# First version of the fused four-layer graph network kernel: a hand-synchronised five-engine software pipeline over 256 graph-passes

A Trainium2 kernel in raw Bass, reviewed for correctness before it was run.

## The reference

~~~python
import numpy as np
import jax
import jax.numpy as jnp
def _softmax(x, axis=-1):
    return jax.nn.softmax(x, axis=axis)
def _gelu(x):
    return jax.nn.gelu(x, approximate=True)
def _silu(x):
    return jax.nn.silu(x)
def _sigmoid(x):
    return jax.nn.sigmoid(x)
def _layernorm(x, axis=-1, eps=1e-05):
    m = jnp.mean(x, axis=axis, keepdims=True)
    v = jnp.var(x, axis=axis, keepdims=True)
    return (x - m) / jnp.sqrt(v + eps)
def _scatter_add(tgt, idx, src, axis=0):
    return tgt.at[idx].add(src)
def _segment_sum(src, seg, n):
    return jax.ops.segment_sum(src, seg, n)
kernel_name = 'mk_adj_resnorm_d4_adj_r2_2f43be'
def setup_inputs(seed: int=0):
    np.random.seed(seed)
    _w = jnp.asarray
    def _rec_inputs():
        import jax
        import jax.numpy as jnp
        _gk = jax.random.key(seed)
        x = -0.0001538 + 1 * jax.random.normal(jax.random.fold_in(_gk, 1), (128, 128, 384), jnp.float32)
        _a = jax.random.bernoulli(jax.random.fold_in(_gk, 2), 0.125, (128, 128, 128))
        _a = jnp.logical_or(_a, jnp.swapaxes(_a, -1, -2))
        _a = jnp.logical_or(_a, jnp.eye(128, dtype=bool))
        adj = _a
        return (x, adj)
    x, adj = _rec_inputs()
    def _L0_gnn_setup():
        import jax, jax.numpy as jnp
        import numpy as np
        B, S, H = (4, 1024, 384)
        NUM_HEADS = 6
        HEAD_SIZE = H // NUM_HEADS
        NEG = -9000000000000000.0
        def _heads(x):
            b, s, _ = x.shape
            return x.reshape(b, s, NUM_HEADS, HEAD_SIZE).transpose(0, 2, 1, 3)
        key = jax.random.key(seed)
        ks = jax.random.split(key, 10)
        seq_inputs = jax.random.normal(ks[0], (B, S, H), dtype=jnp.float32)
        gm = jax.random.randint(ks[1], (B, S, S), 0, 2) > 0
        graph_mask = gm | jnp.eye(S, dtype=bool)[None]
        sc = 1.0 / np.sqrt(H)
        Wq = jax.random.normal(ks[2], (H, H), dtype=jnp.float32) * sc
        bq = jnp.zeros((H,), dtype=jnp.float32)
        Wk = jax.random.normal(ks[3], (H, H), dtype=jnp.float32) * sc
        bk = jnp.zeros((H,), dtype=jnp.float32)
        Wv = jax.random.normal(ks[4], (H, H), dtype=jnp.float32) * sc
        bv = jnp.zeros((H,), dtype=jnp.float32)
        Wf = jax.random.normal(ks[5], (H, H), dtype=jnp.float32) * sc
        bf = jnp.zeros((H,), dtype=jnp.float32)
        return {'seq_inputs': seq_inputs, 'Wq': Wq, 'bq': bq, 'Wk': Wk, 'bk': bk, 'Wv': Wv, 'bv': bv, 'Wf': Wf, 'bf': bf, 'graph_mask': graph_mask}
    _L0_gnn_all = _L0_gnn_setup()
    _L0_gnn_in = {k: v for k, v in _L0_gnn_all.items() if k in ('Wq', 'bq', 'Wk', 'bk', 'Wv', 'bv', 'Wf', 'bf')}
    del _L0_gnn_all
    def _L1_gnn_setup():
        import jax, jax.numpy as jnp
        import numpy as np
        ATT_HEAD = 12
        IN_DIM = 384
        OUT_DIM = IN_DIM // ATT_HEAD
        LEAKY_ALPHA = 0.2
        B, N = (8, 256)
        key = jax.random.key(seed)
        ks = jax.random.split(key, 8)
        feat_in = jax.random.normal(ks[0], (B, N, IN_DIM), dtype=jnp.float32)
        adj = jax.random.randint(ks[1], (B, N, N), 0, 2) > 0
        lim_W = float(np.sqrt(6.0 / (IN_DIM + OUT_DIM)))
        W = jax.random.uniform(ks[2], (ATT_HEAD, IN_DIM, OUT_DIM), minval=-lim_W, maxval=lim_W, dtype=jnp.float32)
        b = jnp.zeros((OUT_DIM,), dtype=jnp.float32)
        lim_w = float(np.sqrt(6.0 / (OUT_DIM + 1)))
        w_src = jax.random.uniform(ks[3], (ATT_HEAD, OUT_DIM, 1), minval=-lim_w, maxval=lim_w, dtype=jnp.float32)
        w_dst = jax.random.uniform(ks[4], (ATT_HEAD, OUT_DIM, 1), minval=-lim_w, maxval=lim_w, dtype=jnp.float32)
        std_H = float(np.sqrt(2.0 / (IN_DIM + IN_DIM)))
        H_w = jax.random.normal(ks[5], (IN_DIM, IN_DIM), dtype=jnp.float32) * std_H
        H_b = jax.random.normal(ks[6], (IN_DIM,), dtype=jnp.float32) * 0.01
        return {'feat_in': feat_in, 'adj': adj, 'W': W, 'b': b, 'w_src': w_src, 'w_dst': w_dst, 'H_w': H_w, 'H_b': H_b}
    _L1_gnn_all = _L1_gnn_setup()
    _L1_gnn_in = {k: v for k, v in _L1_gnn_all.items() if k in ('W', 'b', 'w_src', 'w_dst', 'H_w', 'H_b')}
    del _L1_gnn_all
    def _L2_gnn_setup():
        import jax, jax.numpy as jnp
        import numpy as np
        B, S, H = (4, 1024, 384)
        NUM_HEADS = 6
        HEAD_SIZE = H // NUM_HEADS
        NEG = -9000000000000000.0
        def _heads(x):
            b, s, _ = x.shape
            return x.reshape(b, s, NUM_HEADS, HEAD_SIZE).transpose(0, 2, 1, 3)
        key = jax.random.key(seed)
        ks = jax.random.split(key, 10)
        seq_inputs = jax.random.normal(ks[0], (B, S, H), dtype=jnp.float32)
        gm = jax.random.randint(ks[1], (B, S, S), 0, 2) > 0
        graph_mask = gm | jnp.eye(S, dtype=bool)[None]
        sc = 1.0 / np.sqrt(H)
        Wq = jax.random.normal(ks[2], (H, H), dtype=jnp.float32) * sc
        bq = jnp.zeros((H,), dtype=jnp.float32)
        Wk = jax.random.normal(ks[3], (H, H), dtype=jnp.float32) * sc
        bk = jnp.zeros((H,), dtype=jnp.float32)
        Wv = jax.random.normal(ks[4], (H, H), dtype=jnp.float32) * sc
        bv = jnp.zeros((H,), dtype=jnp.float32)
        Wf = jax.random.normal(ks[5], (H, H), dtype=jnp.float32) * sc
        bf = jnp.zeros((H,), dtype=jnp.float32)
        return {'seq_inputs': seq_inputs, 'Wq': Wq, 'bq': bq, 'Wk': Wk, 'bk': bk, 'Wv': Wv, 'bv': bv, 'Wf': Wf, 'bf': bf, 'graph_mask': graph_mask}
    _L2_gnn_all = _L2_gnn_setup()
    _L2_gnn_in = {k: v for k, v in _L2_gnn_all.items() if k in ('Wq', 'bq', 'Wk', 'bk', 'Wv', 'bv', 'Wf', 'bf')}
    del _L2_gnn_all
    def _L3_gnn_setup():
        import jax, jax.numpy as jnp
        import numpy as np
        ATT_HEAD = 12
        IN_DIM = 384
        OUT_DIM = IN_DIM // ATT_HEAD
        LEAKY_ALPHA = 0.2
        B, N = (8, 256)
        key = jax.random.key(seed)
        ks = jax.random.split(key, 8)
        feat_in = jax.random.normal(ks[0], (B, N, IN_DIM), dtype=jnp.float32)
        adj = jax.random.randint(ks[1], (B, N, N), 0, 2) > 0
        lim_W = float(np.sqrt(6.0 / (IN_DIM + OUT_DIM)))
        W = jax.random.uniform(ks[2], (ATT_HEAD, IN_DIM, OUT_DIM), minval=-lim_W, maxval=lim_W, dtype=jnp.float32)
        b = jnp.zeros((OUT_DIM,), dtype=jnp.float32)
        lim_w = float(np.sqrt(6.0 / (OUT_DIM + 1)))
        w_src = jax.random.uniform(ks[3], (ATT_HEAD, OUT_DIM, 1), minval=-lim_w, maxval=lim_w, dtype=jnp.float32)
        w_dst = jax.random.uniform(ks[4], (ATT_HEAD, OUT_DIM, 1), minval=-lim_w, maxval=lim_w, dtype=jnp.float32)
        std_H = float(np.sqrt(2.0 / (IN_DIM + IN_DIM)))
        H_w = jax.random.normal(ks[5], (IN_DIM, IN_DIM), dtype=jnp.float32) * std_H
        H_b = jax.random.normal(ks[6], (IN_DIM,), dtype=jnp.float32) * 0.01
        return {'feat_in': feat_in, 'adj': adj, 'W': W, 'b': b, 'w_src': w_src, 'w_dst': w_dst, 'H_w': H_w, 'H_b': H_b}
    _L3_gnn_all = _L3_gnn_setup()
    _L3_gnn_in = {k: v for k, v in _L3_gnn_all.items() if k in ('W', 'b', 'w_src', 'w_dst', 'H_w', 'H_b')}
    del _L3_gnn_all
    return {'x': x, 'adj': adj, 'L0_gnn_Wq': _L0_gnn_in['Wq'], 'L0_gnn_bq': _L0_gnn_in['bq'], 'L0_gnn_Wk': _L0_gnn_in['Wk'], 'L0_gnn_bk': _L0_gnn_in['bk'], 'L0_gnn_Wv': _L0_gnn_in['Wv'], 'L0_gnn_bv': _L0_gnn_in['bv'], 'L0_gnn_Wf': _L0_gnn_in['Wf'], 'L0_gnn_bf': _L0_gnn_in['bf'], 'L1_gnn_W': _L1_gnn_in['W'], 'L1_gnn_b': _L1_gnn_in['b'], 'L1_gnn_w_src': _L1_gnn_in['w_src'], 'L1_gnn_w_dst': _L1_gnn_in['w_dst'], 'L1_gnn_H_w': _L1_gnn_in['H_w'], 'L1_gnn_H_b': _L1_gnn_in['H_b'], 'L2_gnn_Wq': _L2_gnn_in['Wq'], 'L2_gnn_bq': _L2_gnn_in['bq'], 'L2_gnn_Wk': _L2_gnn_in['Wk'], 'L2_gnn_bk': _L2_gnn_in['bk'], 'L2_gnn_Wv': _L2_gnn_in['Wv'], 'L2_gnn_bv': _L2_gnn_in['bv'], 'L2_gnn_Wf': _L2_gnn_in['Wf'], 'L2_gnn_bf': _L2_gnn_in['bf'], 'L3_gnn_W': _L3_gnn_in['W'], 'L3_gnn_b': _L3_gnn_in['b'], 'L3_gnn_w_src': _L3_gnn_in['w_src'], 'L3_gnn_w_dst': _L3_gnn_in['w_dst'], 'L3_gnn_H_w': _L3_gnn_in['H_w'], 'L3_gnn_H_b': _L3_gnn_in['H_b']}
def reference(x, adj, L0_gnn_Wq, L0_gnn_bq, L0_gnn_Wk, L0_gnn_bk, L0_gnn_Wv, L0_gnn_bv, L0_gnn_Wf, L0_gnn_bf, L1_gnn_W, L1_gnn_b, L1_gnn_w_src, L1_gnn_w_dst, L1_gnn_H_w, L1_gnn_H_b, L2_gnn_Wq, L2_gnn_bq, L2_gnn_Wk, L2_gnn_bk, L2_gnn_Wv, L2_gnn_bv, L2_gnn_Wf, L2_gnn_bf, L3_gnn_W, L3_gnn_b, L3_gnn_w_src, L3_gnn_w_dst, L3_gnn_H_w, L3_gnn_H_b):
    import jax
    import jax.numpy as jnp
    def _L0_gnn_ref(seq_inputs, Wq, bq, Wk, bk, Wv, bv, Wf, bf, graph_mask):
        import jax, jax.numpy as jnp
        import numpy as np
        B, S, H = (4, 1024, 384)
        NUM_HEADS = 6
        HEAD_SIZE = H // NUM_HEADS
        NEG = -9000000000000000.0
        def _heads(x):
            b, s, _ = x.shape
            return x.reshape(b, s, NUM_HEADS, HEAD_SIZE).transpose(0, 2, 1, 3)
        q = _heads(seq_inputs @ Wq + bq)
        k = _heads(seq_inputs @ Wk + bk)
        v = _heads(seq_inputs @ Wv + bv)
        scores = jnp.einsum('bhqd,bhkd->bhqk', q, k) / np.sqrt(HEAD_SIZE)
        bias = jnp.where(graph_mask, 0.0, NEG)[:, None]
        probs = jax.nn.softmax(scores + bias, axis=-1)
        ctx = jnp.einsum('bhqk,bhkd->bhqd', probs, v)
        ctx = ctx.transpose(0, 2, 1, 3).reshape(seq_inputs.shape[0], seq_inputs.shape[1], H)
        return ctx @ Wf + bf
    def _L1_gnn_ref(feat_in, adj, W, b, w_src, w_dst, H_w, H_b):
        import jax, jax.numpy as jnp
        import numpy as np
        ATT_HEAD = 12
        IN_DIM = 384
        OUT_DIM = IN_DIM // ATT_HEAD
        LEAKY_ALPHA = 0.2
        B, N = (8, 256)
        h = jnp.einsum('bnd,ade->bane', feat_in, W)
        th = jnp.tanh(h)
        attn_src = jnp.einsum('bane,aeo->bano', th, w_src)
        attn_dst = jnp.einsum('bane,aeo->bano', th, w_dst)
        attn = attn_src + jnp.swapaxes(attn_dst, 2, 3)
        attn = jnp.where(attn >= 0, attn, LEAKY_ALPHA * attn)
        mask = ~adj[:, None, :, :]
        attn = jnp.where(mask, jnp.float32(-999.0), attn)
        attn = jax.nn.softmax(attn, axis=-1)
        feat_out = jnp.einsum('banm,bame->bane', attn, h) + b
        feat_out = jnp.swapaxes(feat_out, 1, 2).reshape(feat_in.shape[0], feat_in.shape[1], -1)
        feat_out = jax.nn.elu(feat_out)
        gate = jax.nn.sigmoid(feat_in @ H_w.T + H_b)
        return gate * feat_out + (1.0 - gate) * feat_in
    def _L2_gnn_ref(seq_inputs, Wq, bq, Wk, bk, Wv, bv, Wf, bf, graph_mask):
        import jax, jax.numpy as jnp
        import numpy as np
        B, S, H = (4, 1024, 384)
        NUM_HEADS = 6
        HEAD_SIZE = H // NUM_HEADS
        NEG = -9000000000000000.0
        def _heads(x):
            b, s, _ = x.shape
            return x.reshape(b, s, NUM_HEADS, HEAD_SIZE).transpose(0, 2, 1, 3)
        q = _heads(seq_inputs @ Wq + bq)
        k = _heads(seq_inputs @ Wk + bk)
        v = _heads(seq_inputs @ Wv + bv)
        scores = jnp.einsum('bhqd,bhkd->bhqk', q, k) / np.sqrt(HEAD_SIZE)
        bias = jnp.where(graph_mask, 0.0, NEG)[:, None]
        probs = jax.nn.softmax(scores + bias, axis=-1)
        ctx = jnp.einsum('bhqk,bhkd->bhqd', probs, v)
        ctx = ctx.transpose(0, 2, 1, 3).reshape(seq_inputs.shape[0], seq_inputs.shape[1], H)
        return ctx @ Wf + bf
    def _L3_gnn_ref(feat_in, adj, W, b, w_src, w_dst, H_w, H_b):
        import jax, jax.numpy as jnp
        import numpy as np
        ATT_HEAD = 12
        IN_DIM = 384
        OUT_DIM = IN_DIM // ATT_HEAD
        LEAKY_ALPHA = 0.2
        B, N = (8, 256)
        h = jnp.einsum('bnd,ade->bane', feat_in, W)
        th = jnp.tanh(h)
        attn_src = jnp.einsum('bane,aeo->bano', th, w_src)
        attn_dst = jnp.einsum('bane,aeo->bano', th, w_dst)
        attn = attn_src + jnp.swapaxes(attn_dst, 2, 3)
        attn = jnp.where(attn >= 0, attn, LEAKY_ALPHA * attn)
        mask = ~adj[:, None, :, :]
        attn = jnp.where(mask, jnp.float32(-999.0), attn)
        attn = jax.nn.softmax(attn, axis=-1)
        feat_out = jnp.einsum('banm,bame->bane', attn, h) + b
        feat_out = jnp.swapaxes(feat_out, 1, 2).reshape(feat_in.shape[0], feat_in.shape[1], -1)
        feat_out = jax.nn.elu(feat_out)
        gate = jax.nn.sigmoid(feat_in @ H_w.T + H_b)
        return gate * feat_out + (1.0 - gate) * feat_in
    x = _layernorm(x + _L0_gnn_ref(x, L0_gnn_Wq, L0_gnn_bq, L0_gnn_Wk, L0_gnn_bk, L0_gnn_Wv, L0_gnn_bv, L0_gnn_Wf, L0_gnn_bf, adj), axis=-1)
    x = _layernorm(x + _L1_gnn_ref(x, adj, L1_gnn_W, L1_gnn_b, L1_gnn_w_src, L1_gnn_w_dst, L1_gnn_H_w, L1_gnn_H_b), axis=-1)
    x = _layernorm(x + _L2_gnn_ref(x, L2_gnn_Wq, L2_gnn_bq, L2_gnn_Wk, L2_gnn_bk, L2_gnn_Wv, L2_gnn_bv, L2_gnn_Wf, L2_gnn_bf, adj), axis=-1)
    x = _layernorm(x + _L3_gnn_ref(x, adj, L3_gnn_W, L3_gnn_b, L3_gnn_w_src, L3_gnn_w_dst, L3_gnn_H_w, L3_gnn_H_b), axis=-1)
    return x
_drawn_inputs = setup_inputs
def setup_inputs(seed=0):
    import zlib
    import numpy as np
    out = dict(_drawn_inputs(seed))
    spreads = {'L0_gnn_bq': (0.0, 0.301),
     'L0_gnn_bk': (0.0, 2.0),
     'L0_gnn_bv': (0.0, 0.1),
     'L0_gnn_bf': (0.0, 0.1),
     'L1_gnn_b': (0.0, 0.1),
     'L2_gnn_bq': (0.0, 0.373),
     'L2_gnn_bk': (0.0, 2.0),
     'L2_gnn_bv': (0.0, 0.1),
     'L2_gnn_bf': (0.0, 0.1),
     'L3_gnn_b': (0.0, 0.308)}
    factors = {'L1_gnn_w_src': 2.867, 'L1_gnn_H_b': 36.103, 'L3_gnn_H_b': 36.849}
    for name, (base, spread) in spreads.items():
        noise = np.random.default_rng([zlib.crc32(name.encode()), seed]).standard_normal(out[name].shape)
        drawn = base * np.exp(spread * noise) if base else spread * noise
        out[name] = jnp.asarray(drawn.astype(out[name].dtype))
    for name, factor in factors.items():
        out[name] = (out[name] * factor).astype(out[name].dtype)
    return out
~~~

## The kernel

A first version; none has passed the check yet.

The kernel runs attention layer, graph-attention layer, attention layer, graph-attention layer over 128 graphs, as two passes of 128 with an intermediate DRAM tensor `mid`. Each period overlaps three stages: attention for graph `u` (A), the projection and gate half of the graph-attention layer for `u-1` (F), and its softmax, aggregation and norm for `u-2` (B). Warm-up, hand-over and drain periods are unrolled in Python, and the steady state is a hardware loop of two periods per trip on every engine. All ordering is by hand-counted semaphores, and the three W PSUM banks are shared between stages.

~~~python
import concourse.bass as bass
from concourse import mybir
from contextlib import ExitStack
NGRAPH = 128
def _consts():
    import numpy as np
    ident = np.eye(128, dtype=np.float32)
    sel = np.zeros((96, 2, 12, 128), np.float32)
    sd = np.zeros((128, 2, 3, 96), np.float32)
    for g in range(3):
        for a in range(12):
            sel[32 * g + a, 0, a, :] = 1.0
            sel[32 * g + 12 + a, 1, a, :] = 1.0
            sd[32 * (a % 4):32 * (a % 4) + 32, 0, a // 4, 32 * g + a] = 1.0
            sd[32 * (a % 4):32 * (a % 4) + 32, 1, a // 4, 32 * g + 12 + a] = 1.0
    return {"c_ident": ident, "c_sel": sel.reshape(96, -1), "c_sd": sd.reshape(128, -1)}
def build(nc, N, I, mid, out):
    f32, bf16, u8 = mybir.dt.float32, mybir.dt.bfloat16, mybir.dt.uint8
    ALU, ACT, AX = mybir.AluOpType, mybir.ActivationFunctionType, mybir.AxisListType
    D, KT = 384, 3
    AH, DH = 6, 64
    GH, DG = 12, 32
    NEG = -9000000000000000.0 * 8.0
    EPS = 1e-5
    U = 2 * N
    ctx = ExitStack()
    with ctx:
        def sb(name, shape, dt=f32):
            return ctx.enter_context(nc.sbuf_tensor(name, shape, dt))
        def sem(name):
            return ctx.enter_context(nc.semaphore(name))
        def sems(name, n):
            return [sem(f"{name}{i}") for i in range(n)]
        Z = ctx.enter_context(nc.psum_tensor("Z", [128, GH * 128], f32))
        S = ctx.enter_context(nc.psum_tensor("S", [128, 1024], f32))
        W = [ctx.enter_context(nc.psum_tensor(f"W{i}", [128, 512], f32)) for i in range(3)]
        Wq, Wk, Wv, Wf, Wg, Wh = [sb(n, [128, 2, KT, D]) for n in ("Wq", "Wk", "Wv", "Wf", "Wg", "Wh")]
        bq, bk = sb("bq", [128, 2, KT]), sb("bk", [128, 2, KT])
        bv, bf, bg, bh = [sb(n, [128, 2, D]) for n in ("bv", "bf", "bg", "bh")]
        wsrc, wdst = sb("wsrc", [128, 2, KT]), sb("wdst", [128, 2, KT])
        Wsd = sb("Wsd", [128, 2, KT, 96])
        sdmask = sb("sdmask", [128, 2, KT, 96])
        sdtmp = sb("sdtmp", [128, 2, KT, 96])
        ident = sb("ident", [128, 128])
        identb = sb("identb", [128, 128], bf16)
        self32 = sb("self32", [96, 2 * GH * 128])
        selb = sb("selb", [96, 2, GH, 128], bf16)
        masked = sb("masked", [128, 1])
        mhalf = sb("mhalf", [128, 1])
        x = sb("x", [128, 2, D])
        adj = sb("adj", [128, 2, 128], u8)
        nota = sb("nota", [128, 2, 128], u8)
        nb = sb("nb", [128, 128], bf16)
        xb = sb("xb", [128, D])
        xT = sb("xT", [128, KT, 128])
        qT, kT = sb("qT", [128, KT, 128]), sb("kT", [128, KT, 128])
        va = sb("va", [128, AH, DH + 1])
        mT = sb("mT", [128, AH])
        pT = sb("pT", [128, AH, 128])
        ptT = sb("ptT", [128, AH, 128])
        rT = sb("rT", [128, AH])
        cn = sb("cn", [128, D])
        cT = sb("cT", [128, KT, 128])
        y0 = sb("y0", [128, D])
        y = sb("y", [128, 2, D])
        st, mv, ve, rs = sb("st", [128, 6]), sb("mv", [128, 2]), sb("ve", [128, 1]), sb("rs", [128, 1])
        yT = sb("yT", [128, KT, 128])
        ha = sb("ha", [128, 2, GH, DG + 1])
        th = sb("th", [128, D])
        gb = sb("gb", [128, D])
        gt = sb("gt", [128, 2, D])
        thT = sb("thT", [128, KT, 128])
        sd = sb("sd", [96, 128], bf16)
        sr = sb("sr", [96, 128])
        sm = sb("sm", [96, 128], bf16)
        zw = sb("zw", [128, GH, 128])
        L = sb("L", [128, GH, 128])
        mG = sb("mG", [128, GH])
        ptG = sb("ptG", [128, GH, 128])
        rG = sb("rG", [128, GH])
        o, om, oe, oq, od = [sb(n, [128, D]) for n in ("o", "om", "oe", "oq", "od")]
        st2, mv2, ve2, rs2 = sb("st2", [128, 6]), sb("mv2", [128, 2]), sb("ve2", [128, 1]), sb("rs2", [128, 1])
        res = sb("res", [128, 2, D])
        s_const, s_w0, s_w1, s_x, s_adj, s_st = (sem(n) for n in ("s_const", "s_w0", "s_w1", "s_x", "s_adj", "s_st"))
        s_w = [s_w0, s_w1]
        s_setup, s_pset = sem("s_setup"), sem("s_pset")
        p_xT, p_q, p_k, p_v, p_s, p_ptT, p_ctx, p_cT, p_f = (sem("p_" + n) for n in "xT q k v s ptT ctx cT f".split())
        p_yT, p_h, p_g, p_thT, p_sd, p_av = (sem("p_" + n) for n in "yT h g thT sd av".split())
        p_z, p_ptG = sems("p_z", 3), sems("p_ptG", 3)
        a_xT, a_expT, a_ptT, a_cT, a_yT, a_th, a_gt, a_thT, a_e = (sem("a_" + n) for n in "xT expT ptT cT yT th gt thT e".split())
        a_w, a_expG, a_ptG = sems("a_w", 3), sems("a_expG", 3), sems("a_ptG", 3)
        d_q, d_k, d_v, d_mT, d_subT, d_rT, d_cn = (sem("d_" + n) for n in "q k v mT subT rT cn".split())
        d_y0, d_st, d_mv, d_ve, d_y = (sem("d_" + n) for n in "y0 st mv ve y".split())
        d_h, d_gb, d_hi, d_r1, d_mid, d_sp1, d_sd = (sem("d_" + n) for n in "h gb hi r1 mid sp1 sd".split())
        d_L, d_pred, d_mG = sems("d_L", 3), sems("d_pred", 3), sems("d_mG", 3)
        d_rG, d_o, d_om, d_oq, d_od, d_ou, d_os, d_st2, d_mv2, d_ve2, d_res = (
            sem("d_" + n) for n in "rG o om oq od ou os st2 mv2 ve2 res".split())
        g_nb, g_xb, g_nota, g_rs, g_rs2 = (sem("g_" + n) for n in "nb xb nota rs rs2".split())
        g_sub = sems("g_sub", 3)
        W0, W1, W2 = W
        S4 = S[:, :].rearrange("p (b c) -> p b c", b=2)[:, :, 0:384].rearrange("p b (j k) -> p b j k", j=3)
        Z3 = Z[:, :].rearrange("p (a m) -> p a m", m=128)
        t3 = lambda ap: ap[:, 0:D].rearrange("p (t n) -> p t n", t=KT)
        ctxP = W1[:, 0:AH * (DH + 1)].rearrange("p (h d) -> p h d", h=AH)
        avP = W0[:, 0:GH * (DG + 1)].rearrange("p (a e) -> p a e", a=GH)
        slots = lambda ap: ap[:, :, :].rearrange("p (b j) k -> p b j k", b=2)
        bc = lambda ap, n: ap.unsqueeze(len(ap.shape)).to_broadcast(list(ap.shape) + [n])
        def have(u):
            return not isinstance(u, int) or u >= 0
        def run(eng, period):
            def half(v):
                return None if v < 0 or v >= U else v // N
            for lo, hi, loop in ((0, 4, 0), (4, N, 1), (N, N + 2, 0), (N + 2, U, 1), (U, U + 2, 0)):
                if loop and hi > lo:
                    with eng.Fori(lo, hi - 1, 2) as u:
                        for par in range(2):
                            period(u + par if par else u, par, lo // N, lo // N, lo // N)
                else:
                    for u in range(lo, hi):
                        period(u, u % 2, half(u), half(u - 1), half(u - 2))
        block = ctx.enter_context(nc.Block())
        @block.sync
        def _(sp):
            for dst, src in ((ident[:, :], I["c_ident"]), (self32[:, :], I["c_sel"]),
                             (sdmask[:, :, :, :].rearrange("p a t c -> p (a t c)"), I["c_sd"])):
                sp.dma_start(dst, src).then_inc(s_const, 16)
            for i in range(2):
                A_, G_ = f"L{2 * i}_gnn_", f"L{2 * i + 1}_gnn_"
                for t_, n_ in ((Wq, A_ + "Wq"), (Wk, A_ + "Wk"), (Wv, A_ + "Wv"), (Wf, A_ + "Wf"), (Wh, G_ + "H_wT")):
                    sp.dma_start(t_[:, i, :, :], I[n_].rearrange("(t p) n -> p t n", p=128)).then_inc(s_w[i], 16)
                for t in range(KT):
                    sp.dma_start(Wg[:, i, t, :].rearrange("p (a e) -> p a e", a=GH),
                                 I[G_ + "W"][:, t * 128:(t + 1) * 128, :].rearrange("a p e -> p a e")).then_inc(s_w[i], 16)
                for t_, n_ in ((bv, A_ + "bv"), (bf, A_ + "bf"), (bh, G_ + "H_b")):
                    sp.dma_start(t_[:, i, :], I[n_].partition_broadcast(128)).then_inc(s_w[i], 16)
                sp.dma_start(bg[:, i, 0:DG], I[G_ + "b"].partition_broadcast(128)).then_inc(s_w[i], 16)
                for t_, n_ in ((bq, A_ + "bq"), (bk, A_ + "bk"), (wsrc, G_ + "w_src"), (wdst, G_ + "w_dst")):
                    sp.dma_start(t_[:, i, :], I[n_]).then_inc(s_w[i], 16)
            def step(v, par, ld, stv):
                if ld is not None:
                    if have(v - 2):
                        sp.wait_ge(g_xb, v - 1)
                        sp.wait_ge(p_xT, v - 1)
                    if ld == 1:
                        sp.wait_ge(s_st, (v - 4) * 16)
                    sp.dma_start(x[:, par, :], I["x"][v, :, :] if ld == 0 else mid[v - N, :, :]).then_inc(s_x, 16)
                    if have(v - 2):
                        sp.wait_ge(g_nota, v - 1)
                    sp.dma_start(adj[:, par, :], I["adj"][v - ld * N, :, :]).then_inc(s_adj, 16)
                if stv is not None:
                    sp.wait_ge(d_res, v - 3)
                    sp.dma_start(mid[v - 4, :, :] if stv == 0 else out[v - 4 - N, :, :], res[:, par, :]).then_inc(s_st, 16)
            def half(v):
                return None if v < 0 or v >= U else v // N
            for lo, hi, loop in ((0, 4, 0), (4, N, 1), (N, N + 4, 0), (N + 4, U, 1), (U, U + 4, 0)):
                if loop and hi > lo:
                    with sp.Fori(lo, hi - 1, 2) as v:
                        for par in range(2):
                            step(v + par if par else v, par, lo // N, lo // N)
                else:
                    for v in range(lo, hi):
                        step(v, v % 2, half(v), half(v - 4))
            sp.wait_ge(s_st, 16 * U)
        @block.tensor
        def _(pe):
            mm, tr = nc.tensor.matmul, nc.tensor.transpose
            pe.wait_ge(s_setup, 1)
            pe.wait_ge(s_w0, 16 * 16)
            pe.wait_ge(s_w1, 16 * 16)
            def x_transpose(v, par):
                pe.wait_ge(s_x, (v + 1) * 16)
                if have(v - 2):
                    pe.wait_ge(d_r1, v - 1)
                for t in range(KT):
                    last = tr(W2[:, t * 128:(t + 1) * 128], x[:, par, t * 128:(t + 1) * 128], ident[:, :])
                last.then_inc(p_xT, 1)
            x_transpose(0, 0)
            def period(u, par, A, F, B):
                j, k = u - 1, u - 2
                jp = 1 - par
                if B is not None:
                    pe.wait_ge(d_sd, k + 1)
                    for t in range(3):
                        if have(k - 1):
                            pe.wait_ge(a_ptG[t], k)
                        mm(Z[:, t * 512:(t + 1) * 512], sd[:, :], selb[:, 0, 4 * t:4 * t + 4, :],
                           start=True, stop=False)
                        for a in range(4 * t, 4 * t + 4):
                            last = mm(Z3[:, a, :], selb[:, 1, a, :], sd[:, :], start=False, stop=(a == 4 * t + 3))
                        last.then_inc(p_z[t], 1)
                if A is not None:
                    pe.wait_ge(a_xT, u + 1)
                    if have(k - 1):
                        pe.wait_ge(d_o, k)
                    for f in range(KT):
                        for t in range(KT):
                            last = mm(W0[:, f * 128:(f + 1) * 128], Wq[:, A, t, f * 128:(f + 1) * 128], xT[:, t, :],
                                      start=(t == 0), stop=(t == KT - 1))
                    last.then_inc(p_q, 1)
                    if have(j):
                        pe.wait_ge(d_y0, j + 1)
                    for f in range(KT):
                        for t in range(KT):
                            last = mm(W1[:, f * 128:(f + 1) * 128], Wk[:, A, t, f * 128:(f + 1) * 128], xT[:, t, :],
                                      start=(t == 0), stop=(t == KT - 1))
                    last.then_inc(p_k, 1)
                    for t in range(KT):
                        last = mm(W2[:, 0:D], xT[:, t, :], Wv[:, A, t, :], start=(t == 0), stop=(t == KT - 1))
                    last.then_inc(p_v, 1)
                if F is not None:
                    pe.wait_ge(d_y, j + 1)
                    if A is not None:
                        pe.wait_ge(d_q, u + 1)
                    for t in range(KT):
                        last = tr(W0[:, t * 128:(t + 1) * 128], y[:, jp, t * 128:(t + 1) * 128], ident[:, :])
                    last.then_inc(p_yT, 1)
                if A is not None:
                    pe.wait_ge(g_nb, u + 1)
                    if have(j):
                        pe.wait_ge(a_ptT, j + 1)
                    for b in range(2):
                        mm(S[:, b * 512:b * 512 + 384], identb[:, :],
                           nb[:, :].unsqueeze(1).to_broadcast([128, 3, 128]), start=True, stop=False)
                    pe.wait_ge(d_q, u + 1)
                    pe.wait_ge(d_k, u + 1)
                    for f in range(KT):
                        for b in range(2):
                            last = mm(S[:, b * 512 + f * 128:b * 512 + f * 128 + 128], qT[64 * b:64 * b + 64, f, :],
                                      kT[64 * b:64 * b + 64, f, :], start=False, stop=(f == KT - 1))
                    last.then_inc(p_s, 1)
                if F is not None:
                    pe.wait_ge(a_yT, j + 1)
                    if A is not None:
                        pe.wait_ge(d_k, u + 1)
                    for t in range(KT):
                        last = mm(W1[:, 0:D], yT[:, t, :], Wg[:, F, t, :], start=(t == 0), stop=(t == KT - 1))
                    last.then_inc(p_h, 1)
                    if A is not None:
                        pe.wait_ge(d_v, u + 1)
                    for t in range(KT):
                        last = mm(W2[:, 0:D], yT[:, t, :], Wh[:, F, t, :], start=(t == 0), stop=(t == KT - 1))
                    last.then_inc(p_g, 1)
                if A is not None:
                    pe.wait_ge(a_expT, u + 1)
                    for h in range(AH):
                        last = tr(S4[:, h // 3, h % 3, :], pT[:, h, :], ident[:, :])
                    last.then_inc(p_ptT, 1)
                if F is not None:
                    pe.wait_ge(a_th, j + 1)
                    for t in range(KT):
                        last = tr(W0[:, t * 128:(t + 1) * 128], th[:, t * 128:(t + 1) * 128], ident[:, :])
                    last.then_inc(p_thT, 1)
                if A is not None:
                    pe.wait_ge(a_ptT, u + 1)
                    if F is not None:
                        pe.wait_ge(d_h, j + 1)
                    for s in range(AH):
                        h = 2 * (s % 3) + s // 3
                        last = mm(ctxP[:, h, :], ptT[:, s, :], va[:, h, :], start=True, stop=True)
                    last.then_inc(p_ctx, 1)
                if F is not None:
                    pe.wait_ge(a_thT, j + 1)
                    pe.wait_ge(d_gb, j + 1)
                    for t in range(KT):
                        last = mm(W2[0:96, 0:128], Wsd[:, F, t, :], thT[:, t, :], start=(t == 0), stop=(t == KT - 1))
                    last.then_inc(p_sd, 1)
                if B is not None:
                    for t in range(3):
                        pe.wait_ge(a_expG[t], k + 1)
                        for a in range(4 * t, 4 * t + 4):
                            last = tr(Z3[:, a, :], L[:, a, :], ident[:, :])
                        last.then_inc(p_ptG[t], 1)
                if A is not None:
                    pe.wait_ge(d_cn, u + 1)
                    for t in range(KT):
                        last = tr(W1[:, t * 128:(t + 1) * 128], cn[:, t * 128:(t + 1) * 128], ident[:, :])
                    last.then_inc(p_cT, 1)
                if B is not None:
                    if F is not None:
                        pe.wait_ge(a_thT, j + 1)
                    for t in range(3):
                        pe.wait_ge(a_ptG[t], k + 1)
                        for a in range(4 * t, 4 * t + 4):
                            last = mm(avP[:, a, :], ptG[:, a, :], ha[:, par, a, :], start=True, stop=True)
                    last.then_inc(p_av, 1)
                if u + 1 < U if isinstance(u, int) else True:
                    x_transpose(u + 1, jp)
                if A is not None:
                    pe.wait_ge(a_cT, u + 1)
                    for t in range(KT):
                        last = mm(W1[:, 0:D], cT[:, t, :], Wf[:, A, t, :], start=(t == 0), stop=(t == KT - 1))
                    last.then_inc(p_f, 1)
            run(pe, period)
        @block.scalar
        def _(act):
            av = nc.scalar.activation
            def x_transposed(v):
                act.wait_ge(p_xT, v + 1)
                if have(v - 1):
                    act.wait_ge(p_v, v)
                av(xT[:, :, :], t3(W2), ACT.Copy).then_inc(a_xT, 1)
            x_transposed(0)
            def period(u, par, A, F, B):
                j, k = u - 1, u - 2
                if B is not None:
                    for t in range(3):
                        act.wait_ge(p_z[t], k + 1)
                        if have(k - 1):
                            act.wait_ge(d_L[t], k)
                        av(zw[:, 4 * t:4 * t + 4, :], Z3[:, 4 * t:4 * t + 4, :], ACT.Copy, scale=0.2).then_inc(a_w[t], 1)
                if F is not None:
                    act.wait_ge(p_yT, j + 1)
                    if have(j - 1):
                        act.wait_ge(p_g, j)
                    av(yT[:, :, :], t3(W0), ACT.Copy).then_inc(a_yT, 1)
                if A is not None:
                    act.wait_ge(d_subT, u + 1)
                    av(pT[:, :, :], pT[:, :, :], ACT.Exp, scale=DH ** -0.5).then_inc(a_expT, 1)
                if F is not None:
                    act.wait_ge(p_h, j + 1)
                    act.wait_ge(d_h, j + 1)
                    if have(j - 1):
                        act.wait_ge(p_thT, j)
                    av(th[:, :], W1[:, 0:D], ACT.Tanh).then_inc(a_th, 1)
                    act.wait_ge(d_gb, j + 1)
                    if have(j - 2):
                        act.wait_ge(d_ou, j - 1)
                    av(gt[:, 1 - par, :], gb[:, :], ACT.Tanh, scale=0.5).then_inc(a_gt, 1)
                if A is not None:
                    act.wait_ge(p_ptT, u + 1)
                    if have(u - 1):
                        act.wait_ge(p_ctx, u)
                    av(slots(ptT), S4, ACT.Copy).then_inc(a_ptT, 1)
                if F is not None:
                    act.wait_ge(p_thT, j + 1)
                    if have(j - 1):
                        act.wait_ge(p_sd, j)
                    av(thT[:, :, :], t3(W0), ACT.Copy).then_inc(a_thT, 1)
                if B is not None:
                    for t in range(3):
                        act.wait_ge(g_sub[t], k + 1)
                        av(L[:, 4 * t:4 * t + 4, :], L[:, 4 * t:4 * t + 4, :], ACT.Exp).then_inc(a_expG[t], 1)
                    for t in range(3):
                        act.wait_ge(p_ptG[t], k + 1)
                        if have(k - 1):
                            act.wait_ge(p_av, k)
                        av(ptG[:, 4 * t:4 * t + 4, :], Z3[:, 4 * t:4 * t + 4, :], ACT.Copy).then_inc(a_ptG[t], 1)
                if A is not None:
                    act.wait_ge(p_cT, u + 1)
                    if have(u - 1):
                        act.wait_ge(p_f, u)
                    av(cT[:, :, :], t3(W1), ACT.Copy).then_inc(a_cT, 1)
                if u + 1 < U if isinstance(u, int) else True:
                    x_transposed(u + 1)
                if B is not None:
                    act.wait_ge(d_om, k + 1)
                    if have(k - 1):
                        act.wait_ge(d_oq, k)
                    av(oe[:, :], om[:, :], ACT.Exp).then_inc(a_e, 1)
            run(act, period)
        @block.vector
        def _(dve):
            v = nc.vector
            n_set = [0]
            def chained(ins):
                n_set[0] += 1
                ins.then_inc(s_pset, 1)
                dve.wait_ge(s_pset, n_set[0])
            dve.wait_ge(s_const, 16 * 3)
            dve.wait_ge(s_w0, 16 * 16)
            dve.wait_ge(s_w1, 16 * 16)
            chained(v.tensor_copy(identb[:, :], ident[:, :]))
            chained(v.tensor_copy(selb[:, :, :, :].rearrange("p s a m -> p (s a m)"), self32[:, :]))
            for i in range(2):
                chained(v.tensor_tensor(sdtmp[:, 0, :, :], sdmask[:, 0, :, :], bc(wsrc[:, i, :], 96), ALU.mult))
                chained(v.tensor_tensor(sdtmp[:, 1, :, :], sdmask[:, 1, :, :], bc(wdst[:, i, :], 96), ALU.mult))
                chained(v.tensor_tensor(Wsd[:, i, :, :], sdtmp[:, 0, :, :], sdtmp[:, 1, :, :], ALU.add))
                for c in range(1, GH):
                    chained(v.tensor_copy(bg[:, i, c * DG:(c + 1) * DG], bg[:, i, 0:DG]))
            chained(v.memset(va[:, :, :], 1.0))
            chained(v.memset(ha[:, :, :, :], 1.0))
            chained(v.memset(mhalf[:, :], -0.5))
            v.memset(masked[:, :], -999.0).then_inc(s_setup, 1)
            dve.wait_ge(s_setup, 1)
            def y_sum(j):
                dve.wait_ge(p_f, j + 1)
                dve.wait_ge(g_xb, j + 1)
                if have(j - 1):
                    dve.wait_ge(d_y, j)
                v.tensor_tensor(y0[:, :], W1[:, 0:D], xb[:, :], ALU.add).then_inc(d_y0, 1)
                dve.wait_ge(d_y0, j + 1)
                v.bn_stats(st[:, :], y0[:, :]).then_inc(d_st, 1)
                dve.wait_ge(d_st, j + 1)
                v.bn_aggr(mv[:, :], st[:, :]).then_inc(d_mv, 1)
                dve.wait_ge(d_mv, j + 1)
                v.tensor_scalar(ve[:, :], mv[:, 1:2], EPS, None, ALU.add).then_inc(d_ve, 1)
            def y_norm(j, jp):
                dve.wait_ge(g_rs, j + 1)
                if have(j - 2):
                    dve.wait_ge(d_os, j - 1)
                    dve.wait_ge(p_yT, j - 1)
                v.tensor_scalar(y[:, jp, :], y0[:, :], mv[:, 0:1], rs[:, :], ALU.subtract, ALU.mult).then_inc(d_y, 1)
            def period(u, par, A, F, B):
                j, k = u - 1, u - 2
                jp = 1 - par
                if F is not None:
                    y_sum(j)
                if k is not None and B is not None:
                    for t in range(3):
                        dve.wait_ge(a_w[t], k + 1)
                        if have(k - 1):
                            dve.wait_ge(p_ptG[t], k)
                        v.tensor_tensor(L[:, 4 * t:4 * t + 4, :], Z3[:, 4 * t:4 * t + 4, :],
                                        zw[:, 4 * t:4 * t + 4, :], ALU.max).then_inc(d_L[t], 1)
                if F is not None:
                    y_norm(j, jp)
                if A is not None:
                    dve.wait_ge(p_q, u + 1)
                    if have(u - 1):
                        dve.wait_ge(p_s, u)
                    v.tensor_tensor(qT[:, :, :], t3(W0), bc(bq[:, A, :], 128), ALU.add).then_inc(d_q, 1)
                if B is not None:
                    dve.wait_ge(g_nota, k + 1)
                    for t in range(3):
                        dve.wait_ge(d_L[t], k + 1)
                        v.copy_predicated(L[:, 4 * t:4 * t + 4, :],
                                          nota[:, par, :].unsqueeze(1).to_broadcast([128, 4, 128]),
                                          masked[:, :].unsqueeze(1).to_broadcast([128, 4, 128])).then_inc(d_pred[t], 1)
                if A is not None:
                    dve.wait_ge(p_k, u + 1)
                    v.tensor_tensor(kT[:, :, :], t3(W1), bc(bk[:, A, :], 128), ALU.add).then_inc(d_k, 1)
                if B is not None:
                    for t in range(3):
                        dve.wait_ge(d_pred[t], k + 1)
                        if have(k - 1):
                            dve.wait_ge(g_sub[t], k)
                        v.tensor_reduce(mG[:, 4 * t:4 * t + 4], L[:, 4 * t:4 * t + 4, :], AX.X, ALU.max)\
                         .then_inc(d_mG[t], 1)
                if A is not None:
                    dve.wait_ge(p_v, u + 1)
                    if have(u - 1):
                        dve.wait_ge(p_ctx, u)
                    v.tensor_tensor(va[:, :, 0:DH], W2[:, 0:D].rearrange("p (h d) -> p h d", h=AH),
                                    bv[:, A, :].rearrange("p (h d) -> p h d", h=AH), ALU.add).then_inc(d_v, 1)
                    dve.wait_ge(p_s, u + 1)
                    v.tensor_reduce(mT[:, :].rearrange("p (b j) -> p b j", b=2), S4, AX.X, ALU.max).then_inc(d_mT, 1)
                    dve.wait_ge(d_mT, u + 1)
                    if have(u - 1):
                        dve.wait_ge(p_ptT, u)
                    v.tensor_tensor(slots(pT), S4, bc(mT[:, :].rearrange("p (b j) -> p b j", b=2), 128),
                                    ALU.subtract).then_inc(d_subT, 1)
                if F is not None:
                    dve.wait_ge(p_h, j + 1)
                    if have(j - 2):
                        dve.wait_ge(p_av, j - 1)
                    v.tensor_tensor(ha[:, jp, :, 0:DG], W1[:, 0:D].rearrange("p (a e) -> p a e", a=GH),
                                    bg[:, F, :].rearrange("p (a e) -> p a e", a=GH), ALU.add).then_inc(d_h, 1)
                    dve.wait_ge(p_g, j + 1)
                    if have(j - 1):
                        dve.wait_ge(a_gt, j)
                    v.tensor_tensor(gb[:, :], W2[:, 0:D], bh[:, F, :], ALU.add).then_inc(d_gb, 1)
                if A is not None:
                    dve.wait_ge(p_ctx, u + 1)
                    v.reciprocal(rT[:, :].unsqueeze(2), ctxP[:, :, DH:DH + 1]).then_inc(d_rT, 1)
                    dve.wait_ge(d_rT, u + 1)
                    if have(u - 1):
                        dve.wait_ge(p_cT, u)
                    v.tensor_tensor(cn[:, :].rearrange("p (h d) -> p h d", h=AH), ctxP[:, :, 0:DH],
                                    bc(rT[:, :], DH), ALU.mult).then_inc(d_cn, 1)
                if F is not None:
                    dve.wait_ge(p_sd, j + 1)
                    if have(j - 1):
                        dve.wait_ge(p_z[2], j)
                    v.tensor_copy(sd[:, :], W2[0:96, 0:128]).then_inc(d_hi, 1)
                    dve.wait_ge(d_hi, j + 1)
                    v.tensor_tensor(sr[:, :], W2[0:96, 0:128], sd[:, :], ALU.subtract).then_inc(d_r1, 1)
                    dve.wait_ge(d_r1, j + 1)
                    v.tensor_copy(sm[:, :], sr[:, :]).then_inc(d_mid, 1)
                    v.tensor_copy(sd[32:64, :], sr[32:64, :]).then_inc(d_sp1, 1)
                    dve.wait_ge(d_mid, j + 1)
                    dve.wait_ge(d_sp1, j + 1)
                    v.tensor_tensor(sd[64:96, :], sr[64:96, :], sm[64:96, :], ALU.subtract).then_inc(d_sd, 1)
                if B is not None:
                    dve.wait_ge(p_av, k + 1)
                    v.reciprocal(rG[:, :].unsqueeze(2), avP[:, :, DG:DG + 1]).then_inc(d_rG, 1)
                    dve.wait_ge(d_rG, k + 1)
                    v.tensor_tensor(o[:, :].rearrange("p (a e) -> p a e", a=GH), avP[:, :, 0:DG], bc(rG[:, :], DG),
                                    ALU.mult).then_inc(d_o, 1)
                    dve.wait_ge(d_o, k + 1)
                    if have(k - 1):
                        dve.wait_ge(a_e, k)
                    v.tensor_scalar(om[:, :], o[:, :], 0.0, None, ALU.min).then_inc(d_om, 1)
                    dve.wait_ge(a_e, k + 1)
                    v.scalar_tensor_tensor(oq[:, :], o[:, :], 0.0, oe[:, :], ALU.max, ALU.add).then_inc(d_oq, 1)
                    dve.wait_ge(d_oq, k + 1)
                    v.scalar_tensor_tensor(od[:, :], oq[:, :], 1.0, y[:, par, :], ALU.subtract, ALU.subtract)\
                     .then_inc(d_od, 1)
                    dve.wait_ge(d_od, k + 1)
                    dve.wait_ge(a_gt, k + 1)
                    v.scalar_tensor_tensor(oq[:, :], gt[:, par, :], 1.0, od[:, :], ALU.add, ALU.mult).then_inc(d_ou, 1)
                    dve.wait_ge(d_ou, k + 1)
                    v.scalar_tensor_tensor(od[:, :], y[:, par, :], 4.0, oq[:, :], ALU.mult, ALU.add).then_inc(d_os, 1)
                    dve.wait_ge(d_os, k + 1)
                    v.bn_stats(st2[:, :], od[:, :]).then_inc(d_st2, 1)
                    dve.wait_ge(d_st2, k + 1)
                    v.bn_aggr(mv2[:, :], st2[:, :]).then_inc(d_mv2, 1)
                    dve.wait_ge(d_mv2, k + 1)
                    v.tensor_scalar(ve2[:, :], mv2[:, 1:2], 4.0 * EPS, None, ALU.add).then_inc(d_ve2, 1)
                    dve.wait_ge(g_rs2, k + 1)
                    if have(k - 2):
                        dve.wait_ge(s_st, (k - 1) * 16)
                    v.tensor_scalar(res[:, par, :], od[:, :], mv2[:, 0:1], rs2[:, :], ALU.subtract, ALU.mult)\
                     .then_inc(d_res, 1)
            run(dve, period)
        @block.gpsimd
        def _(pool):
            g = nc.gpsimd
            pool.wait_ge(s_setup, 1)
            def period(u, par, A, F, B):
                j, k = u - 1, u - 2
                jp = 1 - par
                if F is not None:
                    pool.wait_ge(d_ve, j + 1)
                    g.tensor_tensor(rs[:, :], ve[:, :], mhalf[:, :], ALU.pow).then_inc(g_rs, 1)
                if A is not None:
                    pool.wait_ge(s_adj, (u + 1) * 16)
                    if have(u - 1):
                        pool.wait_ge(p_s, u)
                    g.tensor_scalar(nb[:, :], adj[:, par, :], -NEG, NEG, ALU.mult, ALU.add).then_inc(g_nb, 1)
                    pool.wait_ge(s_x, (u + 1) * 16)
                    if have(u - 1):
                        pool.wait_ge(d_y0, u)
                    g.tensor_tensor(xb[:, :], x[:, par, :], bf[:, A, :], ALU.add).then_inc(g_xb, 1)
                if B is not None:
                    for t in range(3):
                        pool.wait_ge(d_mG[t], k + 1)
                        g.tensor_tensor(L[:, 4 * t:4 * t + 4, :], L[:, 4 * t:4 * t + 4, :],
                                        bc(mG[:, 4 * t:4 * t + 4], 128), ALU.subtract).then_inc(g_sub[t], 1)
                if F is not None:
                    if have(j - 2):
                        pool.wait_ge(d_pred[2], j - 1)
                    g.tensor_scalar(nota[:, jp, :], adj[:, jp, :], -1.0, 1.0, ALU.mult, ALU.add).then_inc(g_nota, 1)
                if B is not None:
                    pool.wait_ge(d_ve2, k + 1)
                    g.tensor_tensor(rs2[:, :], ve2[:, :], mhalf[:, :], ALU.pow).then_inc(g_rs2, 1)
            run(pool, period)
def kernel(**inputs):
    import numpy as np
    import concourse.bacc as bacc
    from concourse.bass_utils import run_bass_kernel_spmd
    N = NGRAPH
    nc = bacc.Bacc("TRN2", target_bir_lowering=False, num_devices=1)
    arrays = {}
    for name, a in inputs.items():
        a = np.asarray(a)
        if name == "adj":
            a = a.view(np.uint8)
        if name.endswith("H_w"):
            name, a = name + "T", a.T
        if name.endswith(("bq", "bk", "w_src", "w_dst")):
            a = a.reshape(3, 128).T
        arrays["in_" + name] = np.ascontiguousarray(a)
    arrays.update({"in_" + n: a for n, a in _consts().items()})
    aps = {n[3:]: nc.dram_tensor(n, a.shape, mybir.dt.from_np(a.dtype), kind="ExternalInput").ap()
           for n, a in arrays.items()}
    mid = nc.dram_tensor("mid", (N, 128, 384), mybir.dt.float32, kind="Internal").ap()
    out = nc.dram_tensor("out", (N, 128, 384), mybir.dt.float32, kind="ExternalOutput").ap()
    build(nc, N, aps, mid, out)
    r = run_bass_kernel_spmd(nc, [arrays], core_ids=[0])
    return r.results[0]["out"]
~~~

## The check

The check is the build for the chip, then a run in the instruction-level simulator with its race detector on. The run must end, and the outputs must be finite and agree with the reference within bounds. The ways it can end:

A. it passes
B. a data race: two accesses to the same memory (SBUF, PSUM or DRAM) that nothing orders, a PSUM bank conflict among them
C. a semaphore race: a wait that different increments can meet, or an increment or clear that is not ordered with a wait and can change what the wait sees
D. deadlock or hang: instructions wait on each other for ever, whether the build finds the cycle, the simulator stops, or the run times out
E. NaN or inf turns up in an output or on the way
F. wrong values: finite, but they differ from the reference by more than the check allows
G. a read of memory that was never written or still holds another tile's data, or an access out of bounds
H. the build refuses the kernel: no space, an operand or instruction that the hardware rules do not allow, or a check of the builder such as low-precision accumulation
I. the chip stops the program with an error

## The review, before the run

**Space.** SBUF comes to roughly 162 KB per partition, under the usable 208 KiB. PSUM is Z 3 + S 2 + W 3 = 8 banks. About 94 semaphores are used. `s_w[i]` gets 5+3+3+1+4 = 16 DMAs, matching `16 * 16`.

**PSUM banks.**
- W0: q waits `d_o`, yT waits `d_q`, th waits `a_th`, and av waits `a_thT`.
- W1: k waits `d_y0`, h waits `d_k`, ctx waits `d_h` and `a_th`, cn waits `d_cn`, and f waits `a_cT`.
- W1 has two reading engines, and `act.wait_ge(d_h, j + 1)` keeps them apart.
- W2: v waits `a_xT`, g waits `d_v`, sd waits `d_gb`, and the next x transpose waits `d_r1`.
- Z: the DVE max waits `a_w[t]`, so ACT and DVE never share a bank, and the next Z write waits `a_ptG[t]`.
- S: rewritten only after `a_expT` and `a_ptT`.
- At u = 0 no explicit `d_v` wait exists. `a_expT` and `d_cn` come later in DVE order, so in-order completion covers it.

**SBUF reuse.** `y`, `ha`, `gt`, `nota`, `x`, `adj` and `res` alternate by parity, and each has a wait counted for index minus 2. Single buffers (`xT`, `qT`, `pT`, `ptT`, `cn`, `cT`, `sd`, `L`, `zw`, `xb`, `nb`) wait on the previous reader. DVE read-after-write pairs carry own-semaphore waits. `mid` loads wait for every store issued so far.

**Numerics.** `NEG` is scaled by 8 and Exp scales by 1/8, so the mask agrees. The three-way bf16 split of `sd` keeps about fp32 precision. The gate uses 4y + (1+tanh)(elu−y) with 4·EPS, which is consistent with the layer norm. The ones columns of `va` and `ha` survive their rewrites. Slot-to-head mapping `2 * (s % 3) + s // 3` matches S.

**Order inside a period.** Walking PE, ACT, DVE, Pool and SP through a middle period shows no cycle. Every wait points to the previous period or to an earlier step.

**Ends of the loops.** This is where the counts must be checked.
- `run` uses segments (0,4), loop (4,128), (128,130), loop (130,256), (256,258).
- The second loop is `Fori(130, 255, 2)`, so its last trip has u = 254. The `par = 1` copy is then period 255 = U−1.
- The prefetch guard is `if u + 1 < U if isinstance(u, int) else True:`. In a loop `u` is a register expression, so the guard is always True.
- In the first loop this is right: period 127 prefetches graph-pass 128, which SP loads from `mid`.
- In the second loop period 255 also calls `x_transpose(256, 0)`, which does `pe.wait_ge(s_x, (v + 1) * 16)`, that is 257·16 = 4112.
- SP issues an x load only when `ld is not None`. In its tail segment (256,260) `half(v)` returns None. There are 256 loads, so `s_x` ends at 4096.
- PE therefore stops at 4112 before issuing the last `p_f` matmuls. ACT stops in `x_transposed(256)` on `p_xT` ≥ 257.
- DVE `y_sum(255)` never gets `p_f` ≥ 256, `d_res` stops short of 256, and SP never reaches `s_st` ≥ 4096.
- Nothing else increments `s_x`, so the wait cannot be met.

**What could stop it earlier.**
- `s_x`, `s_adj` and, in the first pass, `s_st` are shared by two DMAs that may be in flight together. For example, x[0] and x[1] are both issued before any wait. The Trainium skill's DMA page warns that a later transfer's increments can fill an earlier count. If the detector treats one queue's completions as unordered, this would be reported first.
- A builder rule could refuse something: `ALU.pow` on Pool, matmul outputs of [128,512] against a [96,4,128] moving operand, or a u8 predicate.

**Least trusted place.** The prefetch guard in the last trip of the second hardware loop, on both PE and ACT.

Chances: A 1%, B 5%, C 14%, D 66%, E 1%, F 2%, G 1%, H 9%, I 1%.

Forecast: D

## The result

The version failed with a semaphore race.

~~~text
SemaphoreRace: Pool (I-3284) waits for semaphore $104 s_adj >= 16, which can be met by SP (I-88) (incremented it to 16) and also by SP (I-90) (incremented it to 32): on hardware the wait may pass after either.
~~~

## The repair

A later version passed the same check. Against the failing version:

~~~diff
--- before.py
+++ after.py
@@ -81,7 +81,8 @@
         o, om, oe, oq, od = [sb(n, [128, D]) for n in ("o", "om", "oe", "oq", "od")]
         st2, mv2, ve2, rs2 = sb("st2", [128, 6]), sb("mv2", [128, 2]), sb("ve2", [128, 1]), sb("rs2", [128, 1])
         res = sb("res", [128, 2, D])
-        s_const, s_w0, s_w1, s_x, s_adj, s_st = (sem(n) for n in ("s_const", "s_w0", "s_w1", "s_x", "s_adj", "s_st"))
+        s_const, s_w0, s_w1 = (sem(n) for n in ("s_const", "s_w0", "s_w1"))
+        s_x, s_adj, s_st = sems("s_x", 2), sems("s_adj", 2), sems("s_st", 2)
         s_w = [s_w0, s_w1]
         s_setup, s_pset = sem("s_setup"), sem("s_pset")
         p_xT, p_q, p_k, p_v, p_s, p_ptT, p_ctx, p_cT, p_f = (sem("p_" + n) for n in "xT q k v s ptT ctx cT f".split())
@@ -107,6 +108,8 @@
         bc = lambda ap, n: ap.unsqueeze(len(ap.shape)).to_broadcast(list(ap.shape) + [n])
         def have(u):
             return not isinstance(u, int) or u >= 0
+        def dmas(u, par):
+            return 8 * u + 16 - 8 * par
         def run(eng, period):
             def half(v):
                 return None if v < 0 or v >= U else v // N
@@ -142,14 +145,14 @@
                         sp.wait_ge(g_xb, v - 1)
                         sp.wait_ge(p_xT, v - 1)
                     if ld == 1:
-                        sp.wait_ge(s_st, (v - 4) * 16)
-                    sp.dma_start(x[:, par, :], I["x"][v, :, :] if ld == 0 else mid[v - N, :, :]).then_inc(s_x, 16)
+                        sp.wait_ge(s_st[par], dmas(v - N, par))
+                    sp.dma_start(x[:, par, :], I["x"][v, :, :] if ld == 0 else mid[v - N, :, :]).then_inc(s_x[par], 16)
                     if have(v - 2):
                         sp.wait_ge(g_nota, v - 1)
-                    sp.dma_start(adj[:, par, :], I["adj"][v - ld * N, :, :]).then_inc(s_adj, 16)
+                    sp.dma_start(adj[:, par, :], I["adj"][v - ld * N, :, :]).then_inc(s_adj[par], 16)
                 if stv is not None:
                     sp.wait_ge(d_res, v - 3)
-                    sp.dma_start(mid[v - 4, :, :] if stv == 0 else out[v - 4 - N, :, :], res[:, par, :]).then_inc(s_st, 16)
+                    sp.dma_start(mid[v - 4, :, :] if stv == 0 else out[v - 4 - N, :, :], res[:, par, :]).then_inc(s_st[par], 16)
             def half(v):
                 return None if v < 0 or v >= U else v // N
             for lo, hi, loop in ((0, 4, 0), (4, N, 1), (N, N + 4, 0), (N + 4, U, 1), (U, U + 4, 0)):
@@ -160,7 +163,8 @@
                 else:
                     for v in range(lo, hi):
                         step(v, v % 2, half(v), half(v - 4))
-            sp.wait_ge(s_st, 16 * U)
+            for par in range(2):
+                sp.wait_ge(s_st[par], dmas(U - 2 + par, par))
         @block.tensor
         def _(pe):
             mm, tr = nc.tensor.matmul, nc.tensor.transpose
@@ -168,16 +172,22 @@
             pe.wait_ge(s_w0, 16 * 16)
             pe.wait_ge(s_w1, 16 * 16)
             def x_transpose(v, par):
-                pe.wait_ge(s_x, (v + 1) * 16)
+                pe.wait_ge(s_x[par], dmas(v, par))
                 if have(v - 2):
                     pe.wait_ge(d_r1, v - 1)
                 for t in range(KT):
                     last = tr(W2[:, t * 128:(t + 1) * 128], x[:, par, t * 128:(t + 1) * 128], ident[:, :])
                 last.then_inc(p_xT, 1)
-            x_transpose(0, 0)
             def period(u, par, A, F, B):
                 j, k = u - 1, u - 2
                 jp = 1 - par
+                if A is not None:
+                    x_transpose(u, par)
+                if F is not None:
+                    pe.wait_ge(a_cT, j + 1)
+                    for t in range(KT):
+                        last = mm(W1[:, 0:D], cT[:, t, :], Wf[:, F, t, :], start=(t == 0), stop=(t == KT - 1))
+                    last.then_inc(p_f, 1)
                 if B is not None:
                     pe.wait_ge(d_sd, k + 1)
                     for t in range(3):
@@ -283,13 +293,6 @@
                         for a in range(4 * t, 4 * t + 4):
                             last = mm(avP[:, a, :], ptG[:, a, :], ha[:, par, a, :], start=True, stop=True)
                     last.then_inc(p_av, 1)
-                if u + 1 < U if isinstance(u, int) else True:
-                    x_transpose(u + 1, jp)
-                if A is not None:
-                    pe.wait_ge(a_cT, u + 1)
-                    for t in range(KT):
-                        last = mm(W1[:, 0:D], cT[:, t, :], Wf[:, A, t, :], start=(t == 0), stop=(t == KT - 1))
-                    last.then_inc(p_f, 1)
             run(pe, period)
         @block.scalar
         def _(act):
@@ -299,9 +302,10 @@
                 if have(v - 1):
                     act.wait_ge(p_v, v)
                 av(xT[:, :, :], t3(W2), ACT.Copy).then_inc(a_xT, 1)
-            x_transposed(0)
             def period(u, par, A, F, B):
                 j, k = u - 1, u - 2
+                if A is not None:
+                    x_transposed(u)
                 if B is not None:
                     for t in range(3):
                         act.wait_ge(p_z[t], k + 1)
@@ -350,8 +354,6 @@
                     if have(u - 1):
                         act.wait_ge(p_f, u)
                     av(cT[:, :, :], t3(W1), ACT.Copy).then_inc(a_cT, 1)
-                if u + 1 < U if isinstance(u, int) else True:
-                    x_transposed(u + 1)
                 if B is not None:
                     act.wait_ge(d_om, k + 1)
                     if have(k - 1):
@@ -391,6 +393,7 @@
                 dve.wait_ge(d_y0, j + 1)
                 v.bn_stats(st[:, :], y0[:, :]).then_inc(d_st, 1)
                 dve.wait_ge(d_st, j + 1)
+                dve.wait_ge(s_setup, 1)
                 v.bn_aggr(mv[:, :], st[:, :]).then_inc(d_mv, 1)
                 dve.wait_ge(d_mv, j + 1)
                 v.tensor_scalar(ve[:, :], mv[:, 1:2], EPS, None, ALU.add).then_inc(d_ve, 1)
@@ -423,6 +426,7 @@
                     dve.wait_ge(g_nota, k + 1)
                     for t in range(3):
                         dve.wait_ge(d_L[t], k + 1)
+                        dve.wait_ge(s_setup, 1)
                         v.copy_predicated(L[:, 4 * t:4 * t + 4, :],
                                           nota[:, par, :].unsqueeze(1).to_broadcast([128, 4, 128]),
                                           masked[:, :].unsqueeze(1).to_broadcast([128, 4, 128])).then_inc(d_pred[t], 1)
@@ -503,12 +507,13 @@
                     dve.wait_ge(d_os, k + 1)
                     v.bn_stats(st2[:, :], od[:, :]).then_inc(d_st2, 1)
                     dve.wait_ge(d_st2, k + 1)
+                    dve.wait_ge(s_setup, 1)
                     v.bn_aggr(mv2[:, :], st2[:, :]).then_inc(d_mv2, 1)
                     dve.wait_ge(d_mv2, k + 1)
                     v.tensor_scalar(ve2[:, :], mv2[:, 1:2], 4.0 * EPS, None, ALU.add).then_inc(d_ve2, 1)
                     dve.wait_ge(g_rs2, k + 1)
                     if have(k - 2):
-                        dve.wait_ge(s_st, (k - 1) * 16)
+                        dve.wait_ge(s_st[par], dmas(k - 2, par))
                     v.tensor_scalar(res[:, par, :], od[:, :], mv2[:, 0:1], rs2[:, :], ALU.subtract, ALU.mult)\
                      .then_inc(d_res, 1)
             run(dve, period)
@@ -523,11 +528,12 @@
                     pool.wait_ge(d_ve, j + 1)
                     g.tensor_tensor(rs[:, :], ve[:, :], mhalf[:, :], ALU.pow).then_inc(g_rs, 1)
                 if A is not None:
-                    pool.wait_ge(s_adj, (u + 1) * 16)
+                    pool.wait_ge(s_adj[par], dmas(u, par))
                     if have(u - 1):
                         pool.wait_ge(p_s, u)
+                    pool.wait_ge(s_setup, 1)
                     g.tensor_scalar(nb[:, :], adj[:, par, :], -NEG, NEG, ALU.mult, ALU.add).then_inc(g_nb, 1)
-                    pool.wait_ge(s_x, (u + 1) * 16)
+                    pool.wait_ge(s_x[par], dmas(u, par))
                     if have(u - 1):
                         pool.wait_ge(d_y0, u)
                     g.tensor_tensor(xb[:, :], x[:, par, :], bf[:, A, :], ALU.add).then_inc(g_xb, 1)
@@ -539,6 +545,7 @@
                 if F is not None:
                     if have(j - 2):
                         pool.wait_ge(d_pred[2], j - 1)
+                    pool.wait_ge(s_setup, 1)
                     g.tensor_scalar(nota[:, jp, :], adj[:, jp, :], -1.0, 1.0, ALU.mult, ALU.add).then_inc(g_nota, 1)
                 if B is not None:
                     pool.wait_ge(d_ve2, k + 1)
~~~

## Which parts matter

Each of these was run through the same check:

- only the part of the repair at lines 177 to 292 (from `x_transpose(0, 0)`) of the failing version: failed with a semaphore race, as before
- only the part of the repair at lines 302 to 354 (from `x_transposed(0)`) of the failing version: failed with a semaphore race, as before
- only the part of the repair at lines 394 to 506 (from `v.bn_aggr(mv[:, :], st[:, :]).then_inc(d_mv, 1)`) of the failing version: failed with a semaphore race, as before
- the repair without its part at lines 177 to 292 (from `x_transpose(0, 0)`) of the failing version: deadlocked ("DeadlockException: Deadlock detected! / simulate(): machine quiescent with 9 timeline(s) still parked — deadlock: /   core 0 I-1541: parked on SemWait { wait: SyncWait { sync_type: semaphore, id: 103, ant_name: Some("s_x0"), wait_mode: sem_ge_reg, wait_value: None, wait_reg: Some("PE_tmp_1538") }, receive_overhead_ns: 12 }")
- the repair without its part at lines 302 to 354 (from `x_transposed(0)`) of the failing version: deadlocked ("DeadlockException: Deadlock detected! / simulate(): machine quiescent with 43 timeline(s) still parked — deadlock: /   core 0 I-1566: parked on DeviceAcquire { device: Engine { engine: PE, component: WAIT_STAGE }, role: OTHER, parts: DeviceParts { mask: 65535, mode: 0 } }")
- the repair without its part at lines 394 to 506 (from `v.bn_aggr(mv[:, :], st[:, :]).then_inc(d_mv, 1)`) of the failing version: passed the check

## Why

**The fault.** One semaphore, `s_adj`, counts every adjacency load, and two of those loads can be in flight at once. In SP's `step`, the first-pass waits before the adjacency load (`g_xb`, `p_xT` and `sp.wait_ge(g_nota, v - 1)`) are all guarded by `if have(v - 2)`. Steps 0 and 1 are unrolled with integer `v`, so the guard is False for both. `adj[:, 0, :]` and `adj[:, 1, :]` are issued with nothing between them that waits for the first. Each ends in `.then_inc(s_adj, 16)`.

Nothing else increments `s_adj`. The increments "to 16" and "to 32" are therefore the loads of steps 0 and 1, I-88 and I-90. Pool's `pool.wait_ge(s_adj, (u + 1) * 16)` asks for 16 at u = 0. The Trainium skill's DMA page says that completion within one issuing queue is not first-in first-out, and that each DMA adds to the count engine by engine. Sixteen can thus be reached partly by the second load. That is the message: the wait can be met by I-88 and also by I-90.

For `s_adj` the overlap is confined to loads 0 and 1: Pool raises `g_nota` to `v - 1` in period `v-1`, after its own wait for load `v-1`, so each later load is issued after the one before it has landed. `s_x` has the same form at the start, and there it continues in steady state, because none of the waits before x load `v` needs x load `v-1` to have landed. `s_st` has such an overlap in the first pass, where the DVE wait `(k - 1) * 16` can overlap store `k-1`.

**What removes it.** The repair splits `s_x`, `s_adj` and `s_st` by parity and counts with `dmas(u, par)`. For even u this gives 8u + 16 = 16(u/2 + 1); for odd u it gives 8u + 8 = 16((u−1)/2 + 1). That is 16 per same-parity transfer so far.

The next load on `s_adj[par]` waits for `g_nota >= v - 1`, and Pool raises that only after its own wait on the same semaphore for graph `v-2`. The wait for `g_xb >= v - 1` does the same for `s_x[par]`. So each load semaphore has at most one load in flight. Stores are bounded in the same way: DVE waits on `s_st[par]` before it rewrites `res[:, par, :]`. This is a cure, since the ambiguous count no longer exists.

**A second fault, hidden behind the first.** `if u + 1 < U if isinstance(u, int) else True:` is always True in a hardware loop. At u = 255, PE calls `x_transpose(256, 0)` and ACT calls `x_transposed(256)`, but SP loads only 256 tiles. The race is reported at u = 0, before that point.

- Without the repair's PE part, the run deadlocks with a PE-named register wait parked on `s_x0`. By count it wants dmas(256, 0) = 2064, while `s_x0` ends at 128 · 16 = 2048. The tool does not print the value.
- Without the ACT part, the run also deadlocks. In code order, ACT's last loop period reaches `x_transposed(256)` and waits for `p_xT >= 257`, ahead of its `oe` Exp. PE posts only 256. DVE then waits for `a_e`, and PE for DVE. This chain is read from the code; the printed line shows only a parked PE stage.

Moving the transpose and its copy to the start of the period, under `if A is not None`, removes the call for graph 256. The PE part alone and the ACT part alone each still fail with the race, so neither touches it.

**Lines with nothing to do with it.** The `dve.wait_ge(s_setup, 1)` lines before `bn_aggr` and `copy_predicated` are not needed: the repair without them passes. Pool's extra `s_setup` waits repeat a wait that Pool has already passed; leaving them out was not run.

**Not settled.** No run shows the semaphore split alone (not run), nor the split of `s_adj` without `s_x` or `s_st`. Why `s_adj` was reported rather than `s_x` is not shown. Moving the `Wf` matmuls to the next period was never tested apart from the transpose.

## On a chip

Yes. The Trainium skill's DMA page reports this case on trn2: with two in-flight DMAs sharing one semaphore, a wait passed early and some partitions of the new chunk still read stale, so Pool could build the first `nb` from bytes that the load of graph 0 had not yet replaced. By the code, the hidden second fault would also leave PE and ACT waiting for ever.

## The review in hindsight

The review named the cause but chose another letter. Under "What could stop it earlier" it wrote that `s_x`, `s_adj` and `s_st` "are shared by two DMAs that may be in flight together", and cited the skill page that says what follows. It then left the matter on "If the detector treats one queue's completions as unordered" and gave C 14%.

That condition did not need to stay open. The same page says that completion is not first-in first-out per issuing engine, and the check includes a race detector. SP steps 0 and 1 have no wait between their loads, and Pool's first wait on `s_adj` is for 16 of a possible 32.

The order in time was noted ("this would be reported first") but did not decide the odds. The question is which failure comes first. The race sits at u = 0, while the deadlock needs u = 255 on the second hardware loop.

The deadlock trace itself was sound. Runs of the repair without its PE part and without its ACT part both deadlocked, the first on `s_x0`, as the count of loads against waits predicted. It was the second fault in line.

## What to carry to other kernels

For every semaphore that DMAs increment, count how many of its transfers can be in flight when a wait is evaluated. If a later transfer can add to the count, one cure is to give each in-flight buffer slot its own semaphore and check that the slot's next transfer is issued only after a wait for its previous transfer has passed. When moving prefetches into a hardware loop, evaluate the guard at the last trip, since a test on a Python integer does not limit a register index. When two faults are found, place each at its trip number before deciding which one the check will report.
